# A change to a kernel

A Trainium2 kernel in raw Bass. Each change is traced through the code before it is run; then its result is given, and at the end why.

## The inputs

From the reference program:

~~~python
kernel_name = 'mk_conv_preact_d1_conv_nchw512_015b0d'
_drawn_inputs = setup_inputs
def setup_inputs(seed: int = 0):
    np.random.seed(seed)
    _w = jnp.asarray
    def _rec_inputs():
        import jax
        import jax.numpy as jnp
        _gk = jax.random.key(seed)
        x = -0.0001732 + 1 * jax.random.normal(jax.random.fold_in(_gk, 1), (4, 512, 48, 48), jnp.float32)
        return x
    x = _rec_inputs()
    def _L0_conv_setup():
        import jax, jax.numpy as jnp
        import numpy as np
        HEADS = 8
        key = jax.random.key(seed)
        ks = jax.random.split(key, 6)
        b, c, w, h = (4, 512, 48, 48)
        qc, vc = (512, 512)
        s = 1.0 / np.sqrt(c)
        return {'x': jax.random.normal(ks[0], (b, c, w, h), dtype=jnp.float32), 'Wq': jax.random.normal(ks[1], (qc, c), dtype=jnp.float32) * s, 'Wk': jax.random.normal(ks[2], (qc, c), dtype=jnp.float32) * s, 'Wv': jax.random.normal(ks[3], (vc, c), dtype=jnp.float32) * s, 'Wsc': jax.random.normal(ks[4], (vc, c), dtype=jnp.float32) * s, 'gamma': jax.random.normal(ks[5], (1, vc, 1, 1), dtype=jnp.float32)}
    _L0_conv_all = _L0_conv_setup()
    _L0_conv_in = {k: v for k, v in _L0_conv_all.items() if k in ('Wq', 'Wk', 'Wv', 'Wsc', 'gamma', )}
    del _L0_conv_all
    return {
        "x": x,
        "L0_conv_Wq": _L0_conv_in["Wq"],
        "L0_conv_Wk": _L0_conv_in["Wk"],
        "L0_conv_Wv": _L0_conv_in["Wv"],
        "L0_conv_Wsc": _L0_conv_in["Wsc"],
        "L0_conv_gamma": _L0_conv_in["gamma"],
    }
def setup_inputs(seed=0):
    import zlib
    import numpy as np
    out = dict(_drawn_inputs(seed))
    spreads = {}
    factors = {}
    for name, (base, spread) in spreads.items():
        noise = np.random.default_rng([zlib.crc32(name.encode()), seed]).standard_normal(out[name].shape)
        drawn = base * np.exp(spread * noise) if base else spread * noise
        out[name] = jnp.asarray(drawn.astype(out[name].dtype))
    for name, factor in factors.items():
        out[name] = (out[name] * factor).astype(out[name].dtype)
    return out
~~~

## The kernel

This version passes the check below. Parts that the changes do not touch are left out, as marked.

~~~python
from contextlib import ExitStack
import concourse.bass as bass
from concourse import mybir
F32 = mybir.dt.float32
F16 = mybir.dt.float16
BF16 = mybir.dt.bfloat16
ALU = mybir.AluOpType
ACT = mybir.ActivationFunctionType
AX = mybir.AxisListType
P = 128
BATCH, C, N = 4, 512, 48 * 48
HEADS = 8
D = C // HEADS
CT = C // P
BLOCKS = HEADS // 2
CH = 384
NCH = N // CH
QT = CH // P
MT = N // P
V1 = 2 * D + 1
OW = V1 + 1
PB = 3
PAIR = 2 * CH
PARTS = N // CH
GROUP = C // 32
EPS = 1e-5
WS = 64.0
QS = 8.0
ONE = 256.0
SS = QS * QS
UNITS = NCH * MT
TOPS = 2 * UNITS
PACK = 6 * 16
SHARE = 320
G4 = CT * CH
U_W, U_GN, U_SC, U_V, U_QK, U_FIN = 4 * CT, 2, CT * 3, MT, NCH, 3
OPEN_TOPS = (range(0, 6), range(6, 12), range(12, 18), range(18, 27), range(27, 36))
LATE = 5
NORM_UNITS = (5, 8, 11, 14)
WEIGH_UNITS = (2, 4, 6)
Q_PARTS = ((0, 1), (1, NCH // 2))
def build(nc, x, wq, wk, wv, wsc, gamma, out):
    ctx = ExitStack()
    with ctx:
        def sb(name, shape, dt):
            return ctx.enter_context(nc.sbuf_tensor(name, shape, dt))
        def sem(name):
            return ctx.enter_context(nc.semaphore(name))
        QK = sb("QK", [P, 2, 2, 4, N], F16)
        QH, KH, QB, KB = (QK[:, :, :, i, :] for i in range(4))
        V = sb("V", [P, MT, HEADS * V1], F16)
        xh = sb("xh", [P, CT, N], F16)
        xl = sb("xl", [P, CT, N], F16)
        WT = sb("WT", [P, 4, 2, CT, C], F16)
        PE32 = sb("PE32", [P, PB, PAIR], F32)
        PLO = sb("PLO", [P, PB, PAIR], F16)
        xr = sb("xr", [P, N], F32)
        gx = sb("gx", [P, CT, CH], F32)
        attn = sb("attn", [P, N], F32)
        Oe = sb("Oe", [P, 2, QT, V1], F32)
        gam = sb("gam", [P, C], F32)
        identf = sb("identf", [P, P], F32)
        identh = sb("identh", [P, P], F16)
# ... lines 64 to 75 left out
        SL = [ctx.enter_context(nc.psum_tensor(f"SL{i}", [P, 2, 512], F32)) for i in range(2)]
        MX = ctx.enter_context(nc.psum_tensor("MX", [P, 2, 512], F32))
        OB = ctx.enter_context(nc.psum_tensor("OB", [P, 2, 512], F32))
        stage = gx[:, :, :].rearrange("p t n -> p (t n)").bitcast(F16).rearrange(
            "p (s a n) -> p s a n", s=2, a=4)
        gx3 = [t[:, 0:G4].rearrange("p (t n) -> p t n", t=CT) for t in (
            PE32[:, :, :].rearrange("p a n -> p (a n)"), xr, attn)]
        wnat = [t[:, :, :].rearrange("p t n -> p (t n)").bitcast(F32) for t in (xh, xl)]
        xrc = xr[:, :].rearrange("p (s n) -> p s n", s=3)
        s_const = sem("s_const")
        s_wld = [sem(f"s_wld{i}") for i in range(2)]
        s_gam = sem("s_gam")
        s_d = sem("s_d")
        s_hi = sem("s_hi")
        s_dfree = sem("s_dfree")
        s_score = sem("s_score")
        s_exp = sem("s_exp")
        s_rest = sem("s_rest")
        s_restp = sem("s_restp")
        s_pfree = sem("s_pfree")
        s_mx = sem("s_mx")
        s_mxf = sem("s_mxf")
        s_oe = sem("s_oe")
        s_rc = sem("s_rc")
        s_pool = sem("s_pool")
        s_post = sem("s_post")
        s_cc = sem("s_cc")
        s_ct = sem("s_ct")
        s_crow = sem("s_crow")
        s_pack = [sem(f"s_pack{i}") for i in range(2)]
        s_qk = sem("s_qk")
        s_sh = sem("s_sh")
        s_g0 = [sem(f"s_g0{i}") for i in range(3)]
        s_gl = sem("s_gl")
        s_gx = sem("s_gx")
        s_gst = sem("s_gst")
        s_gt = sem("s_gt")
        s_gh = sem("s_gh")
        s_gno = sem("s_gno")
        s_rstd = sem("s_rstd")
        s_gv = sem("s_gv")
        s_mark = sem("s_mark")
        s_spmark = sem("s_spmark")
        s_phase = sem("s_phase")
        s_gn0 = sem("s_gn0")
        s_gn = sem("s_gn")
        s_gs = sem("s_gs")
        s_ld = [sem(f"s_ld{i}") for i in range(3)]
        s_add = sem("s_add")
        s_st = [sem(f"s_st{i}") for i in range(3)]
        block = ctx.enter_context(nc.Block())
        class At:
            def __init__(self):
                self.d = self.hi = self.blk = self.gs = self.gn = self.ring = self.qk = self.mxblk = 0
            def goto_body(self, b):
                self.d = self.d + b * (U_GN + U_SC + U_V + BLOCKS * (U_QK + U_FIN))
                self.hi = self.hi + b * (U_V + BLOCKS * U_QK)
                self.blk = self.blk + b * BLOCKS
                self.gs = self.gs + b
                self.gn = self.gn + b
                self.ring = self.ring + b * (BLOCKS + 4)
                self.qk = self.qk + b * BLOCKS
                self.mxblk = self.mxblk + b * BLOCKS
                return self
        def program(eng, do):
# ... lines 141 to 145 left out
            do.open_norm(at)
            do.qk(at, 0, 0)
            do.qk(at, 0, 1)
            do.opening(at)
            do.shift_parts(at)
            do.qk(at, 1, 0)
            do.shift(at, 0)
            do.qk(at, 1, 1)
            def body(b, at, last):
                for j in range(BLOCKS):
# ... lines 156 to 167 left out
                    if not last or j + 2 < BLOCKS:
                        do.qk(at, (j + 2) % BLOCKS, 0)
                    if following:
                        do.shift(at, (j + 1) % 2)
# ... lines 172 to 175 left out
            def placed(b):
                a = At()
                a.d, a.hi, a.blk, a.gs, a.gn = at.d, at.hi, at.blk, at.gs, at.gn
                a.ring, a.qk, a.mxblk = at.ring, at.qk, at.mxblk
                return a.goto_body(b)
# ... lines 181 to 183 left out
        def open_pieces(half):
            return range(half * 3, half * 3 + 3)
        OPEN_NORM = (3, 4, 5, 0, 1, 2)
        def pairs(eng, part, chunks):
            lo, hi = Q_PARTS[part]
            if hi - lo == 1:
                chunks(lo, 0)
            else:
                with eng.Fori(lo, hi) as a:
                    chunks(a, lo)
        def attend_chunks(eng, chunk):
            chunk(0, True)
            with eng.Fori(1, NCH) as c:
                chunk(c, False)
        def tops_at(k, h, first):
            s = 2 * k + h
            if not first:
                return range(s, s + 1)
            ends = [max(0, e - 2 * LATE) * 2 * MT // (2 * MT - 2 * LATE) for e in (s, s + 1)]
            return range(*ends)
        def exps_before(at):
            return at.blk * UNITS
        class Phases:
            def qk_done(self, at, part):
                lo, hi = Q_PARTS[part]
                at.d += 2 * (hi - lo)
                at.hi += 2 * (hi - lo)
                at.qk += part
            def opened(self, at):
                at.d += U_SC + U_V
                at.hi += U_V
                at.ring += CT
                at.mxblk += 1
            def inside(self, at, inside):
                if inside == "stats":
                    at.gs += 1
                if inside == "norm":
                    at.gn += 1
        @block.sync
        def _(sp):
            class Do(Phases):
                def weights(self, at, half):
                    for i, w in enumerate(((wq, wk), (wv, wsc))[half]):
                        dst = wnat[half][:, i * CT * C:(i + 1) * CT * C]
                        sp.dma_start(dst.rearrange("p (t c) -> p t c", t=CT),
                                     w.rearrange("(t p) c -> p t c", p=P)).then_inc(s_wld[half], 16)
                    if half == 1:
                        sp.dma_start(gam[:, :], gamma.partition_broadcast(P)).then_inc(s_gam, 16)
                def pieces(self, b, done, before):
                    rows = x[bass.ds(b * C, C), :].rearrange("(t p) n -> p t n", p=P)
                    with sp.Fori(0, NCH) as c:
                        sp.wait_ge(done, before + c)
                        sp.dma_start(gx[:, :, :], rows[:, :, bass.ds(c * CH, CH)]).then_inc(s_gx, 16)
                def open_piece(self, c):
                    rows = x[0:C, :].rearrange("(t p) n -> p t n", p=P)
                    sp.dma_start(gx3[c % 3], rows[:, :, c * CH:(c + 1) * CH]).then_inc(s_g0[c % 3], 16)
                def open_stats(self, at, half):
                    for c in open_pieces(half):
                        if c >= 3:
                            sp.wait_ge(s_gst, c - 2)
                        self.open_piece(c)
                    at.gs += half
                def open_norm(self, at):
                    for c in OPEN_NORM[3:]:
                        sp.wait_ge(s_gl, c + 1)
                        self.open_piece(c)
                    at.gn += 1
                def stage_packed(self, at):
                    for u in range(2):
                        sp.wait_ge(s_pack[u], PACK * (NCH // 2) * at.qk)
                    sp.sem_inc(s_spmark, 1)
                def stats(self, at, b):
                    self.stage_packed(at)
                    self.pieces(b, s_gst, NCH * at.gs)
                    at.gs += 1
                def norm(self, at, b):
                    self.stage_packed(at)
                    self.pieces(b, s_gno, NCH * (at.gn - 1) + 1)
                    at.gn += 1
                def root(self, at):
                    at.d += U_GN
                def piece(self, at, n):
                    if isinstance(at.ring, int) and at.ring + n // 3 == 0:
                        return
                    sp.wait_ge(s_st[n % 3], 16 * (at.ring + n // 3))
                def shortcut(self, at, b):
                    xv, ov = (t[bass.ds(b * C, C), :].rearrange("(a r p) n -> p a r n", p=P, r=2)
                              for t in (x, out))
                    def load(n):
                        self.piece(at, n)
                        sp.dma_start(xrc[:, n % 3, :].rearrange("p (r n) -> p r n", r=2),
                                     xv[:, n % 2, :, n // 2 * CH:(n // 2 + 1) * CH]).then_inc(s_ld[n % 3], 16)
                    for n in range(3):
                        load(n)
                    for n in range(U_SC):
                        sp.wait_ge(s_add, 3 * at.ring + n + 1)
                        sp.dma_start(ov[:, n % 2, :, n // 2 * CH:(n // 2 + 1) * CH],
                                     xrc[:, n % 3, :].rearrange("p (r n) -> p r n", r=2)
                                     ).then_inc(s_st[n % 3], 16)
                        if n + 3 < U_SC:
                            load(n + 3)
                    at.ring += CT
                    at.d += U_SC
                def opening(self, at):
                    ring = at.ring
                    self.shortcut(at, 0)
                    at.ring, at.d = ring, at.d - U_SC
                    self.opened(at)
                def values(self, at):
                    at.d += U_V
                    at.hi += U_V
                def qk(self, at, j, part):
                    par = j % 2
                    def chunks(a, lo):
                        for u in range(2):
                            q0 = a * PAIR + u * CH
                            sp.wait_ge(s_qk, at.qk * NCH + a * 2 + u + 1)
                            for h in range(2):
                                hp = slice(h * D, (h + 1) * D)
                                for lane, to, parts in ((0, 0, slice(1, 3)),
                                                        (0, 2, slice(1, 4, 2)),
                                                        (D, 0, slice(0, 3, 2))):
                                    sp.dma_start(QK[lane:lane + D, par, h, to:to + 2, bass.ds(q0, CH)],
                                                 stage[hp, u, parts, :]).then_inc(s_pack[u], 16)
                    pairs(sp, part, chunks)
                    self.qk_done(at, part)
                def shift_parts(self, at):
                    pass
                def shift(self, at, par):
                    sp.wait_ge(s_ct, at.mxblk)
                    for h in range(2):
                        for r in range(2):
                            row = (2 * r + h) * MT
                            sp.dma_start(QB[D + r:D + r + 1, par, h, :].rearrange("o (a n) -> o a n", n=P),
                                         cT[row:row + MT, :]).then_inc(s_crow, 16)
                def attend(self, at, b, j, following, inside):
                    for s in range(3):
                        sp.wait_ge(s_st[s], 16 * at.ring)
                    for n in range(3):
                        sp.dma_start(xrc[:, n, :], out[bass.ds(b * C + j * P, P), n * PAIR:(n + 1) * PAIR]
                                     ).then_inc(s_ld[n], 16)
                    if inside == "stats":
                        self.stats(at, b + 1)
                    if inside == "norm":
                        self.norm(at, b + 1)
                    at.blk += 1
                    at.mxblk += 1 if following else 0
                def finish(self, at, b, j):
                    for n in range(3):
                        sp.wait_ge(s_add, 3 * at.ring + n + 1)
                        sp.dma_start(out[bass.ds(b * C + j * P, P), n * PAIR:(n + 1) * PAIR],
                                     xrc[:, n, :]).then_inc(s_st[n], 16)
                    at.ring += 1
                    at.d += U_FIN
            program(sp, Do())
            for s in range(3):
                sp.wait_ge(s_st[s], 16 * BATCH * (CT + BLOCKS))
        @block.tensor
        def _(pe):
            def claim(at, exps=True):
                if exps and not (isinstance(at.blk, int) and at.blk == 0):
                    pe.wait_ge(s_exp, exps_before(at))
                pe.wait_ge(s_dfree, at.d)
                pe.sem_inc(s_phase, 1)
            def three(dst, terms, beside=lambda: None):
                n = 0
                for lhs, rhs in terms:
                    beside()
                    last = pe.matmul(dst, lhs, rhs, start=n == 0, stop=n == len(terms) - 1)
                    n += 1
                return last
            PARTS3 = [(0, 0), (0, 1), (1, 0)]
            xp = (xh, xl)
            class Do(Phases):
                def weights(self, at, half):
                    pe.wait_ge(s_const, 3)
                    pe.wait_ge(s_wld[half], 32)
                    for w in range(2):
                        wn = wnat[half][:, w * CT * C:(w + 1) * CT * C].rearrange("p (t c) -> p t c", t=CT)
                        for t in range(CT):
# ... lines 364 to 366 left out
                            for o in range(CT):
                                last = pe.transpose(SL[n % 2][:, 0, o * P:(o + 1) * P],
                                                    wn[:, o, t * P:(t + 1) * P], identf[:, :])
                            last.then_inc(s_d, 1)
                    at.d += U_W // 2
                    at.hi += U_W // 2
                def open_stats(self, at, half):
                    at.gs += half
                def root(self, at):
                    claim(at)
                    pe.wait_ge(s_gv, 3 * at.gs - 2)
                    pe.matmul(SL[0][:, 0, 0:CT], gmat[:, :], mv[:, :, 0], start=True, stop=True).then_inc(s_d, 1)
                    pe.wait_ge(s_gv, 3 * at.gs - 1)
                    pe.matmul(SL[1][:, 0, 0:CT], gmat[:, :], gn_var, start=True, stop=True).then_inc(s_d, 1)
                    at.d += U_GN
                def open_norm(self, at):
                    at.gn += 1
                def sum_shortcut(self, at, d, c, n, beside=lambda: None):
                    pe.wait_ge(s_dfree, d - 1)
                    for u in range(2):
                        o0 = (2 * n + u) * P
                        last = three(SL[n][:, u, 0:CH], [
                            (WT[:, 3, wp, t, o0:o0 + P], xp[p][:, t, bass.ds(c * CH, CH)])
                            for t in range(CT) for wp, p in PARTS3], beside)
                    last.then_inc(s_d, 1)
                def sum_values(self, at, d, m, u, beside=lambda: None):
                    pe.wait_ge(s_dfree, d - 1)
                    three(OB[:, u, :], [
                        (xp[p][:, t, bass.ds(m * P, P)], WT[:, 2, wp, t, :])
                        for t in range(CT) for wp, p in PARTS3], beside).then_inc(s_d, 1)
                def shortcut(self, at, b):
                    pe.wait_ge(s_gno, NCH * (at.gn - 1) + 1)
                    claim(at)
                    with pe.Fori(0, NCH) as c:
                        for n in range(2):
                            self.sum_shortcut(at, at.d + 2 * c + n, c, n)
                    at.ring += CT
                    at.d += U_SC
                def values(self, at):
                    pe.wait_ge(s_oe, NCH * at.blk)
                    claim(at)
                    with pe.Fori(0, MT // 2) as a:
                        for u in range(2):
                            self.sum_values(at, at.d + a * 2 + u, a * 2 + u, u)
                    at.d += U_V
                    at.hi += U_V
                def opening(self, at):
                    for u in range(2):
                        pe.wait_ge(s_pack[u], PACK * (NCH // 2) * at.qk)
                    pe.wait_ge(s_const, 5)
                    claim(at)
# ... lines 418 to 423 left out
                            def beside():
                                if count[0] % every == 0 and todo:
                                    k = todo.pop(0)
                                    self.top(0, c * 2 * MT, c, k, not (first and k < 2))
                                count[0] = count[0] + 1
# ... lines 429 to 433 left out
                    self.opened(at)
                def qk(self, at, j, part):
                    def chunks(a, lo):
                        for u in range(2):
                            pe.wait_ge(s_dfree, at.d + (a - lo) * 2 + u - 1)
                            for w in range(2):
                                last = three(SL[u][:, w, 0:CH], [
                                    (WT[:, w, wp, t, j * P:(j + 1) * P],
                                     xp[p][:, t, bass.ds(a * PAIR + u * CH, CH)])
                                    for t in range(CT) for wp, p in PARTS3])
                            last.then_inc(s_d, 1)
                    if part == 0:
                        if isinstance(at.qk, int) and at.qk == 0:
                            pe.wait_ge(s_gl, NCH)
                        claim(at)
                    pairs(pe, part, chunks)
                    self.qk_done(at, part)
                def top(self, par, n, c, k, wait=True):
                    i, h, t = k // (2 * PARTS), k // PARTS % 2, k % PARTS
                    if wait:
                        pe.wait_ge(s_mxf, n + k - 1)
                    pe.matmul(MX[:, k % 2, 0:CH], QH[:, par, h, bass.ds(c * CH + i * P, P)],
                              KH[:, par, h, t * CH:(t + 1) * CH], start=True, stop=True).then_inc(s_mx, 1)
                def shift_parts(self, at):
                    pass
                def shift(self, at, par):
                    pe.wait_ge(s_cc, 3 * at.mxblk)
                    pe.transpose(MX[0:4 * MT, 0, :].bitcast(F16)[:, 0:P], c16[:, :], identh[:, :]
                                 ).then_inc(s_sh, 1)
                def attend(self, at, b, j, following, inside):
# ... lines 464 to 483 left out
                    def chunk(c, first):
                        q = at.blk * NCH + c
                        for k in range(MT):
                            if k == 1 and not first:
                                weigh(q - 1, MT - 1)
                            if k == LATE and first and following:
                                for u in range(2):
                                    pe.wait_ge(s_pack[u], PACK * (NCH // 2) * at.qk)
                            if not (first and k < 2):
                                pe.wait_ge(s_exp, q * MT + k - 1)
# ... lines 494 to 512 left out
                def finish(self, at, b, j):
                    claim(at)
                    pe.wait_ge(s_post, at.blk * NCH + 1)
                    for n in range(U_FIN):
                        if n >= 2:
                            pe.wait_ge(s_dfree, at.d + n - 1)
                        for u in range(2):
                            for i in range(QT):
                                t = (n * 2 + u) * QT + i
                                last = pe.transpose(SL[n % 2][:, u, i * P:(i + 1) * P],
                                                    attn[:, t * P:(t + 1) * P], identf[:, :])
                        last.then_inc(s_d, 1)
# ... lines 525 to 528 left out
        def _(act):
            class Do(Phases):
                def weights(self, at, half):
                    for n in range(half * U_W // 2, (half + 1) * U_W // 2):
                        act.wait_ge(s_d, n + 1)
                        act.activation(WT[:, n // CT, 0, n % CT, :], SL[n % 2][:, 0, :], ACT.Copy,
                                       scale=WS).then_inc(s_hi, 1)
                    at.d += U_W // 2
                    at.hi += U_W // 2
                def open_stats(self, at, half):
                    at.gs += half
                def root(self, at):
                    act.wait_ge(s_gv, 3 * at.gs)
                    act.activation(gn_root, gn_ve, ACT.Sqrt).then_inc(s_gs, 1)
                    at.d += U_GN
                def norm_scale(self, g, c, t):
                    if t == 0:
                        act.wait_ge(s_rstd, g + 1)
                        act.wait_ge(s_gx, 16 * (NCH * (2 * g - 1) + c + 1))
                    act.activation(gx[:, t, :], gx[:, t, :], ACT.Identity, bias=gn_bias[:, t:t + 1],
                                   scale=gn_rstd[:, t:t + 1]).then_inc(s_gt, 1)
                def norm_upper(self, g, c, t):
                    act.wait_ge(s_gt, CT * (NCH * g + c) + t + 1)
                    act.activation(xh[:, t, bass.ds(c * CH, CH)], gx[:, t, :], ACT.Copy).then_inc(s_gh, 1)
                def open_norm(self, at):
                    for n, c in enumerate(OPEN_NORM):
                        act.wait_ge(s_gt, CT * (n + 1))
                        act.activation(xh[:, :, c * CH:(c + 1) * CH], gx3[c % 3], ACT.Copy).then_inc(s_gh, CT)
                    at.gn += 1
                def shortcut(self, at, b):
                    at.ring += CT
                    at.d += U_SC
                def take_values(self, d, m, u):
                    act.wait_ge(s_d, d + 1)
                    vv = V[:, bass.ds(m, 1), :].rearrange("p a (h x) -> p (a h) x", x=V1)
                    act.activation(vv[:, :, D:2 * D], OB[:, u, :].rearrange("p (h d) -> p h d", d=D),
                                   ACT.Copy, scale=QS / WS).then_inc(s_hi, 1)
                def values(self, at):
                    with act.Fori(0, MT // 2) as a:
                        for u in range(2):
                            self.take_values(at.d + a * 2 + u, a * 2 + u, u)
                    at.d += U_V
                    at.hi += U_V
                def opening(self, at):
                    with act.Fori(0, NCH) as c:
                        for n in range(3):
                            self.take_values(at.d + c * 5 + n, c * 3 + n, n % 2)
                    self.opened(at)
                def qk(self, at, j, part):
                    def chunks(a, lo):
                        for u in range(2):
                            act.wait_ge(s_d, at.d + (a - lo) * 2 + u + 1)
                            if not (isinstance(a, int) and isinstance(at.qk, int) and a + at.qk == 0):
                                act.wait_ge(s_pack[u], PACK * (NCH // 2 * at.qk + a))
                            act.activation(stage[:, u, 1:3, :], SL[u][:, :, 0:CH],
                                           ACT.Copy, scale=QS / WS).then_inc(s_hi, 1)
                    if part == 0 and not isinstance(at.qk, int):
                        act.wait_ge(s_gno, NCH * (at.gn - 1) + 1)
                        act.wait_ge(s_gst, NCH * at.gs)
                    pairs(act, part, chunks)
                    self.qk_done(at, part)
                def shift_parts(self, at):
                    pass
                def shift(self, at, par):
                    pass
                def attend(self, at, b, j, following, inside):
                    def evacuate(q):
                        act.wait_ge(s_pfree, (q + 1) * MT)
                        act.wait_ge(s_post, q + 1)
                        act.activation(Oe[:, :, :, :],
                                       OB[:, :, 0:QT * OW].rearrange("p h (i x) -> p h i x", x=OW)[:, :, :, 0:V1],
                                       ACT.Copy).then_inc(s_oe, 1)
                    def chunk(c, first):
                        q = at.blk * NCH + c
                        for k in range(MT):
                            if k == 1 and not first:
                                evacuate(q - 1)
                            act.wait_ge(s_score, q * MT + k + 1)
                            if not (first and k < PB):
                                act.wait_ge(s_pfree, q * MT + k - PB + 1)
                            act.activation(PE32[:, k % PB, :].rearrange("p (h n) -> p h n", h=2),
                                           SL[k % 2][:, :, 0:CH], ACT.Exp, scale=1.0 / SS).then_inc(s_exp, 1)
                            if k in NORM_UNITS and inside == "norm":
                                self.norm_scale(at.gn, c, NORM_UNITS.index(k))
                            if k - 1 in NORM_UNITS and inside == "norm":
                                self.norm_upper(at.gn, c, NORM_UNITS.index(k - 1))
                    attend_chunks(act, chunk)
                    evacuate(at.blk * NCH + NCH - 1)
                    self.inside(at, inside)
                    at.blk += 1
                    at.mxblk += 1 if following else 0
                def finish(self, at, b, j):
                    at.ring += 1
                    at.d += U_FIN
            program(act, Do())
        @block.vector
        def _(dve):
            class Do(Phases):
                def weights(self, at, half):
                    for n in range(half * U_W // 2, (half + 1) * U_W // 2):
                        dve.wait_ge(s_hi, n + 1)
                        nc.vector.scalar_tensor_tensor(
                            out=WT[:, n // CT, 1, n % CT, :], in0=SL[n % 2][:, 0, :], scalar=WS,
                            in1=WT[:, n // CT, 0, n % CT, :], op0=ALU.mult, op1=ALU.subtract
                            ).then_inc(s_dfree, 1)
                    at.d += U_W // 2
                    at.hi += U_W // 2
                def stats_piece(self, g, c, t):
                    if t == 0:
                        dve.wait_ge(s_gx, 16 * (2 * NCH * (g - 1) + c + 1))
                    one = nc.vector.bn_stats(stat[:, t, bass.ds(c * 6, 6)], gx[:, t, :])
                    if t == CT - 1:
                        one.then_inc(s_gst, 1)
                def open_stats(self, at, half):
                    if half == 0:
                        nc.vector.memset(gn[:, :, :], 0.0).then_inc(s_gn0, 1)
                    for c in open_pieces(half):
                        dve.wait_ge(s_g0[c % 3], 16 * (c // 3 + 1))
                        for t in range(CT):
                            last = nc.vector.bn_stats(stat[:, t, c * 6:c * 6 + 6], gx3[c % 3][:, t, :])
                        last.then_inc(s_gst, 1)
                    if half == 1:
                        dve.wait_ge(s_gn0, 1)
                    at.gs += half
                def root(self, at):
                    steps = [(at.gs - 1) * 9]
                    def link(ins):
                        steps[0] = steps[0] + 1
                        ins.then_inc(s_gn, 1)
                        dve.wait_ge(s_gn, steps[0])
# ... lines 659 to 668 left out
                    dve.wait_ge(s_d, at.d + 2)
                    nc.vector.tensor_scalar(gn_ve, SL[1][:, 0, 0:CT], EPS, None, ALU.add).then_inc(s_gv, 1)
                    dve.wait_ge(s_gs, at.gs)
                    link(nc.vector.reciprocal(gn_r, gn_root))
# ... lines 673 to 682 left out
                    def scale(c):
                        dve.wait_ge(s_g0[c % 3], 32 if c >= 3 else 48)
                        for t in range(CT):
                            last = nc.vector.tensor_scalar(
                                gx3[c % 3][:, t, :], gx3[c % 3][:, t, :], gn_mean[:, t:t + 1],
                                gn_rstd[:, t:t + 1], ALU.subtract, ALU.mult)
                        last.then_inc(s_gt, CT)
                    def lower(n):
                        c = OPEN_NORM[n]
                        dve.wait_ge(s_gh, CT * (n + 1))
                        nc.vector.tensor_tensor(xl[:, :, c * CH:(c + 1) * CH], gx3[c % 3],
                                                xh[:, :, c * CH:(c + 1) * CH], ALU.subtract).then_inc(s_gl, 1)
# ... lines 695 to 702 left out
                def add_shortcut(self, d, ring, a, n):
                    dve.wait_ge(s_ld[n % 3], 16 * (ring + a * 2 + n // 3 + 1))
                    dve.wait_ge(s_d, d + 1)
                    piece = xrc[:, n % 3, :].rearrange("p (u n) -> p u n", u=2)
                    nc.vector.scalar_tensor_tensor(
                        out=piece, in0=SL[n % 2][:, :, 0:CH], scalar=1.0 / WS, in1=piece,
                        op0=ALU.mult, op1=ALU.add).then_inc(s_add, 1)
                    dve.wait_ge(s_add, 3 * ring + a * 6 + n + 1)
                    dve.sem_inc(s_dfree, 1)
                def rest_values(self, hi, m, u):
                    dve.wait_ge(s_hi, hi + 1)
                    vv = V[:, bass.ds(m, 1), :].rearrange("p a (h x) -> p (a h) x", x=V1)
                    nc.vector.scalar_tensor_tensor(
                        out=vv[:, :, 0:D], in0=OB[:, u, :].rearrange("p (h d) -> p h d", d=D),
                        scalar=QS / WS, in1=vv[:, :, D:2 * D], op0=ALU.mult, op1=ALU.subtract
                        ).then_inc(s_dfree, 1)
                def shortcut(self, at, b):
                    with dve.Fori(0, 2) as a:
                        for n in range(6):
                            self.add_shortcut(at.d + a * 6 + n, at.ring, a, n)
                    at.ring += CT
                    at.d += U_SC
                def values(self, at):
                    with dve.Fori(0, MT // 2) as a:
                        for u in range(2):
                            self.rest_values(at.hi + a * 2 + u, a * 2 + u, u)
                    at.d += U_V
                    at.hi += U_V
                def opening(self, at):
                    with dve.Fori(0, 2) as a:
                        for e in range(3):
                            c = a * 3 + e
                            for n in range(5):
                                for k in OPEN_TOPS[n]:
                                    self.top(c * 2 * MT, c, k)
                                if n < 3:
                                    self.rest_values(at.hi + c * 3 + n, c * 3 + n, n % 2)
                                else:
                                    self.add_shortcut(at.d + c * 5 + n, at.ring, a, 2 * e + n - 3)
                    self.opened(at)
                def qk(self, at, j, part):
                    def chunks(a, lo):
                        for u in range(2):
                            dve.wait_ge(s_hi, at.hi + (a - lo) * 2 + u + 1)
                            nc.vector.scalar_tensor_tensor(
                                out=stage[:, u, 0:4:3, :], in0=SL[u][:, :, 0:CH], scalar=QS / WS,
                                in1=stage[:, u, 1:3, :], op0=ALU.mult, op1=ALU.subtract).then_inc(s_qk, 1)
                            dve.wait_ge(s_qk, at.qk * NCH + a * 2 + u + 1)
                            dve.sem_inc(s_dfree, 1)
                    pairs(dve, part, chunks)
                    self.qk_done(at, part)
                def top(self, n, c, k):
                    i, h, t = k // (2 * PARTS), k // PARTS % 2, k % PARTS
                    dve.wait_ge(s_mx, n + k + 1)
                    nc.vector.tensor_reduce(mx3[:, h, bass.ds(c * QT * PARTS + i * PARTS + t, 1)],
                                            MX[:, k % 2, 0:CH], AX.X, ALU.max).then_inc(s_mxf, 1)
                def shift_parts(self, at):
                    n = 3 * (at.mxblk - 1)
                    dve.wait_ge(s_mxf, at.mxblk * TOPS)
                    nc.vector.tensor_reduce(cmx[:, :], mx3[:, :, :].rearrange("p h (m t) -> p (h m) t", t=PARTS),
                                            AX.X, ALU.max).then_inc(s_cc, 1)
                    dve.wait_ge(s_cc, n + 1)
                    nc.vector.tensor_scalar(c16[:, 0:2 * MT], cmx[:, :], -1.0 / ONE, None, ALU.mult).then_inc(s_cc, 1)
                    dve.wait_ge(s_cc, n + 2)
                    nc.vector.scalar_tensor_tensor(out=c16[:, 2 * MT:], in0=cmx[:, :], scalar=-1.0 / ONE,
                                                   in1=c16[:, 0:2 * MT], op0=ALU.mult, op1=ALU.subtract
                                                   ).then_inc(s_cc, 1)
                def shift(self, at, par):
                    dve.wait_ge(s_sh, at.mxblk)
                    if not (isinstance(at.mxblk, int) and at.mxblk == 1):
                        dve.wait_ge(s_crow, 64 * (at.mxblk - 1))
                    nc.vector.tensor_copy(cT[:, :], MX[0:4 * MT, 0, :].bitcast(F16)[:, 0:P]).then_inc(s_ct, 1)
                def attend(self, at, b, j, following, inside):
                    def split(q, k):
                        dve.wait_ge(s_exp, q * MT + k + 1)
                        nc.vector.tensor_tensor(
                            PLO[:, k % PB, 0:SHARE], PE32[:, k % PB, 0:SHARE],
                            PE32[:, k % PB, 0:SHARE].bitcast(BF16)[:, 1:2 * SHARE:2],
                            ALU.subtract).then_inc(s_rest, 1)
                    def chunk(c, first):
                        q = at.blk * NCH + c
                        for k in range(MT):
                            for h in range(2):
# ... lines 786 to 795 left out
                    def invert(q):
                        dve.wait_ge(s_oe, q + 1)
                        nc.vector.reciprocal(rc[:, :, :, :], Oe[:, :, :, 2 * D:V1]).then_inc(s_rc, 1)
                    attend_chunks(dve, chunk)
                    split(at.blk * NCH + NCH - 1, MT - 1)
                    invert(at.blk * NCH + NCH - 1)
                    self.inside(at, inside)
                    at.blk += 1
                    at.mxblk += 1 if following else 0
                def finish(self, at, b, j):
                    for n in range(U_FIN):
                        dve.wait_ge(s_ld[n], 16 * (at.ring + 1))
                        dve.wait_ge(s_d, at.d + n + 1)
                        piece = xrc[:, n, :].rearrange("p (u n) -> p u n", u=2)
                        nc.vector.tensor_tensor(piece, SL[n % 2][:, :, 0:CH], piece, ALU.add).then_inc(s_add, 1)
                        dve.wait_ge(s_add, 3 * at.ring + n + 1)
                        dve.sem_inc(s_dfree, 1)
                    at.ring += 1
                    at.d += U_FIN
            program(dve, Do())
        @block.gpsimd
        def _(pool):
            class Do(Phases):
                def constants(self):
                    nc.gpsimd.memset(identf[:, :], 0.0).then_inc(s_pool, 1)
                    nc.gpsimd.memset(identh[:, :], 0.0).then_inc(s_pool, 1)
                    nc.gpsimd.memset(rc[:, :, :, :], 0.0).then_inc(s_post, 1)
                    nc.gpsimd.memset(Oe[:, :, :, :], 0.0).then_inc(s_gno, 1)
                    nc.gpsimd.memset(gmat[:, :], 1.0 / GROUP).then_inc(s_pool, 1)
                    pool.wait_ge(s_pool, 3)
                    for m in (identf, identh):
                        nc.gpsimd.affine_select(out=m[:, :], in_=m[:, :], compare_op=ALU.not_equal, fill=1.0,
                                                base=0, pattern=[[-1, P]], channel_multiplier=1
                                                ).then_inc(s_const, 1)
                    g = gmat[:, :].rearrange("p (g i) -> p g i", i=GROUP)
                    nc.gpsimd.affine_select(out=g, in_=g, compare_op=ALU.is_ge, fill=0.0, base=0,
                                            pattern=[[-GROUP, P // GROUP], [0, GROUP]], channel_multiplier=1
                                            ).then_inc(s_pool, 1)
                    pool.wait_ge(s_pool, 4)
                    nc.gpsimd.affine_select(out=g, in_=g, compare_op=ALU.is_ge, fill=0.0, base=GROUP - 1,
                                            pattern=[[GROUP, P // GROUP], [0, GROUP]], channel_multiplier=-1
                                            ).then_inc(s_const, 1)
                    nc.gpsimd.memset(V[:, :, :].rearrange("p a (h x) -> p (a h) x", x=V1)[:, :, 2 * D:V1],
                                     1.0).then_inc(s_const, 1)
                    pool.wait_ge(s_const, 4)
                    nc.gpsimd.memset(QK[D:D + 2, :, :, 3, :], ONE).then_inc(s_const, 1)
                def weights(self, at, half):
                    at.d += U_W // 2
                    at.hi += U_W // 2
                def open_stats(self, at, half):
                    at.gs += half
                def root(self, at):
                    at.d += U_GN
                def norm_lower(self, g, c, t):
                    pool.wait_ge(s_gh, CT * (NCH * g + c) + t + 1)
                    pool.sem_inc(s_mark, 1)
                    one = nc.gpsimd.tensor_tensor(xl[:, t, bass.ds(c * CH, CH)], gx[:, t, :],
                                                  xh[:, t, bass.ds(c * CH, CH)], ALU.subtract)
                    if t == CT - 1:
                        one.then_inc(s_gno, 1)
                def open_norm(self, at):
                    at.gn += 1
                def opening(self, at):
                    pool.wait_ge(s_gam, 17)
                    self.opened(at)
                def shortcut(self, at, b):
                    at.ring += CT
                    at.d += U_SC
                def values(self, at):
                    at.d += U_V
                    at.hi += U_V
                def qk(self, at, j, part):
                    self.qk_done(at, part)
                def shift_parts(self, at):
                    pass
                def shift(self, at, par):
                    pass
                def attend(self, at, b, j, following, inside):
                    pool.wait_ge(s_d, at.d)
                    def weigh_by(q, c, step):
                        n = 4 + 2 * q
                        sums = Oe[:, :, :, 0:D]
                        if step == 0:
                            pool.wait_ge(s_oe, q + 1)
                            nc.gpsimd.tensor_tensor(sums, sums, Oe[:, :, :, D:2 * D], ALU.add).then_inc(s_pool, 1)
                            return
                        if step == 1:
                            pool.wait_ge(s_rc, q + 1)
                            pool.wait_ge(s_pool, n + 1)
                            nc.gpsimd.tensor_tensor(sums, sums, rc[:, :, :, :].to_broadcast([P, 2, QT, D]),
                                                    ALU.mult).then_inc(s_pool, 1)
                            return
                        pool.wait_ge(s_pool, n + 2)
                        pool.sem_inc(s_mark, 1)
                        g = gam[:, j * P:(j + 1) * P].rearrange("p (h o d) -> p h o d", h=2, o=1)
                        nc.gpsimd.tensor_tensor(
                            attn[:, bass.ds(c * CH, CH)].rearrange("p (i h d) -> p h i d", h=2, d=D),
                            sums, g.to_broadcast([P, 2, QT, D]), ALU.mult).then_inc(s_post, 1)
                    def chunk(c, first):
                        q = at.blk * NCH + c
                        for k in range(MT):
                            pool.wait_ge(s_exp, q * MT + k + 1)
                            nc.gpsimd.tensor_tensor(
                                PLO[:, k % PB, SHARE:], PE32[:, k % PB, SHARE:],
                                PE32[:, k % PB, SHARE:].bitcast(BF16)[:, 1:2 * (PAIR - SHARE):2],
                                ALU.subtract).then_inc(s_restp, 1)
                            if k in WEIGH_UNITS and not first:
                                weigh_by(q - 1, c - 1, WEIGH_UNITS.index(k))
                            if k - 3 in NORM_UNITS and inside == "norm":
                                self.norm_lower(at.gn, c, NORM_UNITS.index(k - 3))
                    attend_chunks(pool, chunk)
                    for step in range(3):
                        weigh_by(at.blk * NCH + NCH - 1, NCH - 1, step)
                    self.inside(at, inside)
                    at.blk += 1
                    at.mxblk += 1 if following else 0
                def finish(self, at, b, j):
                    at.ring += 1
                    at.d += U_FIN
            do = Do()
            do.constants()
            program(pool, do)
def kernel(x, L0_conv_Wq, L0_conv_Wk, L0_conv_Wv, L0_conv_Wsc, L0_conv_gamma):
    import numpy as np
# ... lines 920 to 930 left out
    args = [nc.dram_tensor(k, a.shape, F32, kind="ExternalInput").ap() for k, a in arrays.items()]
    out = nc.dram_tensor("out", (BATCH * C, N), F32, kind="ExternalOutput").ap()
# ... lines 933 to 936 left out
~~~

## The check

Each version is built for the chip and then run in the instruction-level simulator with its race detector on. The run must end, and the outputs must be finite and agree with the reference within bounds. A version can fail by a data race, a semaphore race, a deadlock, NaN or inf, wrong values, a read of memory that it has not written, or a refusal by the build. The simulator fills memory that was never written with NaN and refuses most reads of bytes that still belong to an earlier tile. The race detector takes semaphore waits and drains, with what follows from them, as order. Queue order serves between TensorE's matmuls and transposes, except in the row-tile case below; on another engine it does not order a compute instruction's write after an earlier compute instruction's read, whatever the distance. It also counts as data races, when nothing orders them, two engines on one PSUM bank and 32-partition quadrant, reads included; two matmuls from different row tiles of one tiling mode into one bank and quadrant; and two Pool instructions in which different Q7 cores both read or both write the same 16 partitions, the cores being counted from each operand's start partition. A wait on an engine's compute instruction covers its earlier compute instructions. Most reads of SBUF or PSUM bytes last written under another tensor's name are refused, padding included.

## Change 1, to the kernel above

~~~diff
--- before.py
+++ after.py
@@ -30,7 +30,10 @@
 SS = QS * QS
 UNITS = NCH * MT
 TOPS = 2 * UNITS
-PACK = 6 * 16
+HI, HI_KLO, QLO_HI = slice(1, 3), slice(1, 4, 2), slice(0, 3, 2)
+PACK_ACT, PACK_DVE, PACK_POOL = (0, 0, 0, HI), (0, 0, 2, HI_KLO), (1, D, 0, QLO_HI)
+PACK_FAR = ((0, D, 0, QLO_HI), (1, 0, 0, HI), (1, 0, 2, HI_KLO))
+PACK = 3 * 16 + 3
 SHARE = 320
 G4 = CT * CH
 U_W, U_GN, U_SC, U_V, U_QK, U_FIN = 4 * CT, 2, CT * 3, MT, NCH, 3
@@ -103,6 +106,7 @@
         s_ct = sem("s_ct")
         s_crow = sem("s_crow")
         s_pack = [sem(f"s_pack{i}") for i in range(2)]
+        s_copy = sem("s_copy")
         s_qk = sem("s_qk")
         s_sh = sem("s_sh")
         s_g0 = [sem(f"s_g0{i}") for i in range(3)]
@@ -298,13 +302,9 @@
                         for u in range(2):
                             q0 = a * PAIR + u * CH
                             sp.wait_ge(s_qk, at.qk * NCH + a * 2 + u + 1)
-                            for h in range(2):
-                                hp = slice(h * D, (h + 1) * D)
-                                for lane, to, parts in ((0, 0, slice(1, 3)),
-                                                        (0, 2, slice(1, 4, 2)),
-                                                        (D, 0, slice(0, 3, 2))):
-                                    sp.dma_start(QK[lane:lane + D, par, h, to:to + 2, bass.ds(q0, CH)],
-                                                 stage[hp, u, parts, :]).then_inc(s_pack[u], 16)
+                            for h, lane, to, parts in PACK_FAR:
+                                sp.dma_start(QK[lane:lane + D, par, h, to:to + 2, bass.ds(q0, CH)],
+                                             stage[h * D:(h + 1) * D, u, parts, :]).then_inc(s_pack[u], 16)
                     pairs(sp, part, chunks)
                     self.qk_done(at, part)
                 def shift_parts(self, at):
@@ -580,8 +580,12 @@
                             act.wait_ge(s_d, at.d + (a - lo) * 2 + u + 1)
                             if not (isinstance(a, int) and isinstance(at.qk, int) and a + at.qk == 0):
                                 act.wait_ge(s_pack[u], PACK * (NCH // 2 * at.qk + a))
-                            act.activation(stage[:, u, 1:3, :], SL[u][:, :, 0:CH],
+                            act.activation(stage[:, u, HI, :], SL[u][:, :, 0:CH],
                                            ACT.Copy, scale=QS / WS).then_inc(s_hi, 1)
+                            h, lane, to, parts = PACK_ACT
+                            act.wait_ge(s_hi, at.hi + (a - lo) * 2 + u + 1)
+                            act.activation(QK[lane:lane + D, j % 2, h, to:to + 2, bass.ds(a * PAIR + u * CH, CH)],
+                                           stage[lane:lane + D, u, parts, :], ACT.Copy).then_inc(s_pack[u], 1)
                     if part == 0 and not isinstance(at.qk, int):
                         act.wait_ge(s_gno, NCH * (at.gn - 1) + 1)
                         act.wait_ge(s_gst, NCH * at.gs)
@@ -749,6 +753,10 @@
                                 in1=stage[:, u, 1:3, :], op0=ALU.mult, op1=ALU.subtract).then_inc(s_qk, 1)
                             dve.wait_ge(s_qk, at.qk * NCH + a * 2 + u + 1)
                             dve.sem_inc(s_dfree, 1)
+                            h, lane, to, parts = PACK_DVE
+                            nc.vector.tensor_copy(
+                                QK[lane:lane + D, j % 2, h, to:to + 2, bass.ds(a * PAIR + u * CH, CH)],
+                                stage[lane:lane + D, u, parts, :]).then_inc(s_pack[u], 1)
                     pairs(dve, part, chunks)
                     self.qk_done(at, part)
                 def top(self, n, c, k):
@@ -865,6 +873,20 @@
                     at.d += U_V
                     at.hi += U_V
                 def qk(self, at, j, part):
+                    h, lane, to, parts = PACK_POOL
+                    def chunks(a, lo):
+                        for u in range(2):
+                            pool.wait_ge(s_qk, at.qk * NCH + a * 2 + u + 1)
+                            pool.sem_inc(s_mark, 1)
+                            nc.gpsimd.tensor_copy(
+                                QK[lane:lane + D, j % 2, h, to:to + 2, bass.ds(a * PAIR + u * CH, CH)],
+                                stage[lane:lane + D, u, parts, :]).then_inc(s_copy, 1)
+                            pool.wait_ge(s_copy, at.qk * NCH + a * 2 + u + 1)
+                            pool.sem_inc(s_pack[u], 1)
+                    if part == 0:
+                        pool.wait_ge(s_post, at.blk * NCH + 1)
+                        pool.sem_inc(s_mark, 1)
+                    pairs(pool, part, chunks)
                     self.qk_done(at, part)
                 def shift_parts(self, at):
                     pass
~~~

### Trace

1. The hunks, in order.
 - Constants: slices `HI`, `HI_KLO`, `QLO_HI`; tuples `PACK_ACT`, `PACK_DVE`, `PACK_POOL`, `PACK_FAR`; `PACK` goes from 96 to 3 * 16 + 3 = 51.
 - A semaphore `s_copy` is added.
 - SP `qk`: six DMAs per (a, u) become three; they still add 16 each to `s_pack[u]`.
 - ACT `qk`: after the `stage` write, a wait on its own `s_hi` and a copy of `stage` into `QK`, +1 on `s_pack[u]`.
 - DVE `qk`: a `tensor_copy` from `stage` to `QK`, +1 on `s_pack[u]`.
 - Pool `qk`: a wait on `s_post`, then per (a, u) a wait on `s_qk`, a `tensor_copy`, a wait on `s_copy` and `sem_inc(s_pack[u], 1)`.

2. Are all six old pieces still written? Old pieces for each h: lane 0, `to` 0, parts 1:3; lane 0, `to` 2, parts 1:4:2; lane 64, `to` 0, parts 0:3:2.
 For h=0: ACT takes the first, DVE the second, and `PACK_FAR` entry (0, D, 0, QLO_HI) the third. For h=1: `PACK_FAR` takes the first two and Pool takes (1, D, 0, QLO_HI).
 Sources: ACT and DVE read `stage[0:64]`, Pool reads `stage[64:128]`, the DMAs read `stage[h * D:(h + 1) * D]`. Each equals the old `hp`. The engine copies keep input and output on the same partitions. The map is complete and the destination bytes are disjoint.

3. Counts on `s_pack[u]`. Each (a, u) gives 48 from DMAs plus ACT, DVE and Pool, 51 in all. There are a = 0 in part 0 and a = 1, 2 in part 1, so 153 per block, equal to `PACK * (NCH // 2)`.
 First trip: a=0, `at.qk`=0, ACT does not wait. At a=1 ACT waits for 51, at a=2 for 102; for the next block's a=0, 153.
 Could a later piece's increments fill an earlier wait? ACT's copy for piece n+1 comes after ACT's wait for 51 * n. DVE's copy needs `s_hi` from ACT's later write; SP and Pool need `s_qk` from DVE after that. No increment of piece n+1 can precede ACT's wait, so exactly the full total satisfies it.

4. The other waiters of `s_pack`. PE waits for `PACK * (NCH // 2) * at.qk` in `opening` and at `k == LATE`; the next increments need `s_d` from a PE matmul issued after that wait. SP's `stage_packed` runs before the `gx` loads, and ACT's next part 0 waits on `s_gno` and `s_gst`, which follow from those loads. Both are ordered.

5. Does mixing DMA and engine increments spoil the semaphore? The Trainium skill's DMA page advises one dedicated semaphore, zero at first DMA use, waited at multiples of 16. Its reason is that an intermediate count does not tell which bytes landed. Here every wait is for the full sum, with nothing later in flight, so the count does tell. ACT's +1 may land before the first DMA, which departs from that advice. The kernel already has `pool.wait_ge(s_gam, 17)` on a semaphore fed 16 by a DMA, though the line adding the 1 is left out. No printed line refuses such a use; some doubt remains.

6. ACT's copy. `act.wait_ge(s_hi, at.hi + (a - lo) * 2 + u + 1)`: only ACT raises `s_hi`. After weights it is 16 and `at.hi` is 16; at qk(0,0) the two waits are for 17 and 18, and part 1 starts from 18 and waits for 19 to 22. `opened` adds 18 and ACT's opening does 6 * 3. The wait is met by the activation just issued, so read-after-write is closed without a hang.
 The copy reads `stage` 1:3 while DVE writes 0 and 3 and only reads 1:3, so there is no overlap. ACT's next write to the same u waits on `s_pack[u]`, which includes its own copy.

7. DVE's copy. It reads slots 1 and 3. Slot 1 is ordered by `s_hi`, slot 3 by `dve.wait_ge(s_qk, ...)` two lines above. DVE's next write of slots 0 and 3 for that u waits on `s_hi`, which ACT raises only after the full pack count. The write-after-read is closed by a semaphore chain, not by queue order. `s_dfree` is still raised after `s_qk`, so the PSUM release is unchanged.

8. Are old readers of `QK` done before the engines overwrite it? qk(j+2) reuses parity j % 2, read by PE in attend j and in the tops before it. ACT writes after `s_d` of a matmul that PE issues later, and a wait on that instruction covers the earlier ones. DVE and Pool follow through `s_hi` and `s_qk`. New readers wait for 153 * `at.qk`, at `opening` or `LATE`. The inner lines of `attend` are partly left out, but those waits are printed. `shift` writes partitions 64 and 65 of slot 2, which no engine copy touches; Pool's `ONE` is in slot 3.

9. Pool's cores. The copy starts at partition 64, so core 0 works on partitions 64 to 79, where a full-height instruction uses core 4. Can an earlier full-height instruction still run?
 Constants: `pool.wait_ge(s_const, 4)` follows the V memset and covers everything before. Only `memset(QK[D:D + 2, ...])` comes after, also starting at 64, so also core 0 there.
 Later blocks: attend ends with `weigh_by(..., step)` up to step 2, raising `s_post`. One initial increment from the `rc` memset plus 6 per block gives 7 after one block; part 0 waits for `at.blk * NCH + 1` = 7. The last step 2 is later than every PLO subtraction and `norm_lower` (last at k = 17), so all are covered.
 Between part 0 and part 1 no Pool instruction is issued by the printed methods. After each copy `pool.wait_ge(s_copy, ...)` stands before anything else.

10. Pool's counts: `s_copy` for at.qk=0 waits 1, 2 (a=0), 3, 4, 5, 6; the next block starts at 7. One increment per copy, so exact. The `s_pack` increment comes after the `s_copy` wait, so it truly signals completion.

11. Deadlock? Pool's `s_post` wait concerns its own earlier work. Its `s_qk` wait needs PE, ACT, DVE, which run the same phase order; ACT at a=1 needs Pool's copy at a=0, which needs only `s_qk`. In the opening Pool reaches qk straight from constants. `pool.wait_ge(s_gam, 17)` comes after qk(0,1); DVE's printed `opening` does not raise it. No cycle shows.

12. Reuse of `gx` as `stage`: SP's `stage_packed` now covers ACT, DVE and Pool reads through the 51. The opening uses `gx3`, which lies in PE32, xr and attn, not gx.

13. Legality and values. All three copies are SBUF to SBUF in fp16, which Pool may do; the slot steps are free-dimension steps. Largest column: a=2, u=1 gives 1920 + 384 = 2304 = N. FP32 arithmetic carries fp16 values exactly through a copy. No SBUF is added, and one more semaphore among about fifty fits in 256.

14. Weighing: the riskiest new access is Pool's copy at partition 64 against full-height Pool work, closed by `pool.wait_ge(s_post, at.blk * NCH + 1)` before and `pool.wait_ge(s_copy, ...)` after. The shared `s_pack` count is next, closed by the exact total of 51. No fault was found, so the forecast is a pass.

Verdict before the run: it passes the check (chance of passing: 84 in 100).

### Result

The version passed the check.

## Why change 1 passed

A near version failed with a data race:

~~~text
RaceCondition: Serialization hazard (Pool instruction with Q7 core 0 reading SBUF partitions 64-79 then Pool instruction with Q7 core 4 reading SBUF partitions 64-79): the earlier instruction is Pool instruction #28 and engine Pool is only synchronized with Pool instructions through #26 when the current instruction issues; two Q7 cores both reading, or both writing, the same 16 SBUF partitions at the same time can corrupt data and hang the Pool engine (seen on trn2 hardware). Make the Pool engine wait for the earlier instruction's completion before it issues the current one.
Earlier instruction:
[cut]
~~~

From that version to this one:

~~~diff
--- before.py
+++ after.py
@@ -107,4 +107,5 @@
         s_crow = sem("s_crow")
         s_pack = [sem(f"s_pack{i}") for i in range(2)]
+        s_copy = sem("s_copy")
         s_qk = sem("s_qk")
         s_sh = sem("s_sh")
@@ -880,5 +881,10 @@
                             nc.gpsimd.tensor_copy(
                                 QK[lane:lane + D, j % 2, h, to:to + 2, bass.ds(a * PAIR + u * CH, CH)],
-                                stage[lane:lane + D, u, parts, :]).then_inc(s_pack[u], 1)
+                                stage[lane:lane + D, u, parts, :]).then_inc(s_copy, 1)
+                            pool.wait_ge(s_copy, at.qk * NCH + a * 2 + u + 1)
+                            pool.sem_inc(s_pack[u], 1)
+                    if part == 0:
+                        pool.wait_ge(s_post, at.blk * NCH + 1)
+                        pool.sem_inc(s_mark, 1)
                     pairs(pool, part, chunks)
                     self.qk_done(at, part)
~~~

The place most likely to break is Pool's new `tensor_copy` at partition 64. `PACK_POOL` is `(1, D, 0, QLO_HI)`, so both operands start at partition 64 and core 0 works on partitions 64-79. Full-height Pool instructions, such as the `PLO` subtractions and `weigh_by`, reach those partitions with core 4. The rule comes from the message: two Pool instructions in which different cores both read the same 16 partitions need a wait on the earlier one's completion.

After a copy, `pool.wait_ge(s_copy, at.qk * NCH + a * 2 + u + 1)` keeps the order: one increment per copy, values 1 to 6 in the first block. Before part 0, `pool.wait_ge(s_post, at.blk * NCH + 1)` does. `s_post` starts at 1 from the `rc` memset and gains 6 per block, so after one block it stands at 7, raised by the last step of `weigh_by`, behind all earlier Pool work.

The near version raised `s_pack[u]` from the copy and had neither wait. Its message names a core 0 read of 64-79 followed by a core 4 read, Pool synchronized only through #26 while the earlier instruction is #28. That is the copy-then-full-height direction, which the `s_copy` wait closes; the instructions' text is cut, but in the printed Pool code only the new copy reads from a start at partition 64, so the pair is a copy and a later full-height instruction.

The trace in hindsight. The forecast was right, and step 9 decided it: it set core 0 against core 4 on partitions 64 to 79 and closed both sides with the `s_post` and `s_copy` waits.

The recount holds: 3 * 16 + 3 = 51 per piece, 153 per block, `s_post` 7 after one block, `s_copy` 1 to 6, last column 2304.



Step 5's doubt about engine and DMA increments on one semaphore is settled for the checker. The chip was not run, though every wait is for a full sum. Step 8 rests partly on left-out lines of `attend`, and step 11 on left-out lines of `program`. Step 9's claim that no Pool instruction stands between the two parts rests on the printed methods.

To carry over. When a Pool instruction starting at partition 64 is added among Pool instructions starting at partition 0 that both read, or both write, the same partitions as it does, check that a wait or an explicit drain on Pool covers completion both before it and after it, because different Q7 cores then serve the same partitions.
